# A change to a kernel

A Trainium2 kernel in raw Bass. Each change is traced through the code before it is run; then its result is given, and at the end why.

## The inputs

From the reference program:

~~~python
kernel_name = 'mk_xattn_ffn_d2_seqx_r8_412e62'
~~~

The reference program's inputs, by name, type and shape:

~~~text
x: float32 [8, 128, 256]
ctx_2048: float32 [8, 128, 256]
L0_xattn_encoding: float32 [2, 1, 1, 256, 8]
L0_xattn_Wq: float32 [128, 128]
L0_xattn_bq: float32 [128]
L0_xattn_Wk: float32 [128, 128]
L0_xattn_bk: float32 [128]
L0_xattn_Wv: float32 [128, 128]
L0_xattn_bv: float32 [128]
L0_xattn_Wm: float32 [128, 128]
L0_xattn_bm: float32 [128]
L0_ffn_router_weight: float32 [16, 256]
L0_ffn_e_bias: float32 [16]
L0_ffn_w_up: float32 [16, 256, 128]
L0_ffn_w_down: float32 [16, 128, 256]
L0_ffn_shared_up: float32 [256, 512]
L0_ffn_shared_down: float32 [512, 256]
L1_xattn_Wq: float32 [256, 256]
L1_xattn_Wk: float32 [256, 256]
L1_xattn_Wv: float32 [256, 256]
L1_ffn_W: float32 [256, 256]
L1_ffn_bias: float32 [256]
L1_ffn_rw1: float32 [64, 256]
L1_ffn_rb1: float32 [64]
L1_ffn_rw2: float32 [32, 64]
L1_ffn_rb2: float32 [32]
L1_ffn_A: float32 [16, 16, 256]
L1_ffn_B: float32 [16, 256, 16]
L1_ffn_gates: float32 [16]
~~~

## The kernel

This version passes the check below. Parts that the changes do not touch are left out, as marked.

~~~python
from contextlib import ExitStack
import numpy as np
import concourse.bass as bass
from concourse import mybir
F32 = mybir.dt.float32
BF16 = mybir.dt.bfloat16
I32 = mybir.dt.int32
ALU = mybir.AluOpType
ACT = mybir.ActivationFunctionType
AX_X = mybir.AxisListType.X
P = 128
NB = 8
D = 256
HD = 8
LN_EPS = 1e-5
RMS_EPS = 1e-6
SCALE = HD ** -0.5
# ... lines 18 to 20 left out
VROW = 40
QUADS = 4
# ... lines 23 to 34 left out
TILES = 2 * TOK // P + NE - 1
TILE_PAIRS = (TILES + 1) // 2
IN_DEPTH = 6
OUT_DEPTH = 4
CTX_PAIRS = NB // 2
class Steps:
    def __init__(self, eng, sem):
        self.eng, self.sem, self.base, self.n = eng, sem, 0, 0
    def then(self, ins):
        self.n += 1
        ins.then_inc(self.sem, 1)
        self.eng.wait_ge(self.sem, self.base + self.n)
# ... lines 47 to 51 left out
def build(nc, t, out):
    with ExitStack() as ctx:
        def sb(name, shape, dt=F32):
            return ctx.enter_context(nc.sbuf_tensor(name, shape, dt))
        def sem(name):
            return ctx.enter_context(nc.semaphore(name))
        psum = ctx.enter_context(nc.psum_tensor("psum", [P, 8, 512], F32))
# ... lines 59 to 64 left out
        ctx_all = sb("ctx_all", [P, NB, D])
# ... lines 66 to 85 left out
        vt = [sb(f"vt{i}", [P, 2, 16, VROW]) for i in range(2)]
# ... lines 87 to 104 left out
        before = sb("before", [P, P], BF16)
        ones16 = sb("ones16", [P, P], BF16)
        page_no = sb("page_no", [P, TILES, NE])
        earlier = sb("earlier", [P, 4, 4])
        beats = sb("beats", [P, 2, NB, 4, 4])
        zero_row = sb("zero_row", [P, D])
        pages = sb("pages", [P, 2, NE], I32)
        page_end = sb("page_end", [P, NE + 1])
        picked = sb("picked", [P, 2, NB, NE])
        slot_f = sb("slot_f", [P, 2 * NB])
        slots = sb("slots", [P, 2 * NB], I32)
        weight = sb("weight", [P, 2, NB])
        owner = sb("owner", [P, 2, TILES])
        inv_var = sb("inv_var", [P, NB])
        owner_i = sb("owner_i", [P, TILES], I32)
        hot_t = sb("hot_t", [P, NB, NE])
        top = [sb(f"top{i}", [P, NB]) for i in range(2)]
        top_i = sb("top_i", [P, NB])
        comb = sb("comb", [P, NB, NE])
# ... lines 124 to 129 stand in the diff
        ss = sb("ss", [P, 64])
        rs = sb("rs", [P, 64])
        qkn = sb("qkn", [P, 2, D])
        wd = sb("wd", [P, 2, 2 * D])
        wb = sb("wb", [P, 2, D])
        w1 = sb("w1", [P, 2, RH])
        w2 = sb("w2", [2 * RH, 2, NE])
        nrb1 = sb("nrb1", [2 * RH, 2])
        eh = sb("eh", [2 * RH, HALF // 2])
        zh = sb("zh", [2 * RH, HALF // 2])
        wxa = [sb(f"wxa{i}", [P, D]) for i in range(4)]
        wxaT = [sb(f"wxaT{i}", [P, 2, P]) for i in range(2)]
        scr = nc.dram_tensor("stack_scratch", (SETS, 2, P * 8, D), BF16, kind="Internal").ap()
        keys = nc.dram_tensor("key_scratch", (NB, P * 8, D), BF16, kind="Internal").ap()
        sorted_x = nc.dram_tensor("sorted_x", (TILES * P, D), F32, kind="Internal").ap()
        sorted_y = nc.dram_tensor("sorted_y", (TILES * P, D), F32, kind="Internal").ap()
        x_in = [sem(f"x_in{i}") for i in range(2)]
        w_in = sem("w_in")
# ... lines 148 to 152 left out
        misc_full = sem("misc_full")
# ... lines 154 to 156 left out
        pv_done = sem("pv_done")
# ... lines 158 to 208 left out
        k_rest = sem("k_rest")
# ... lines 210 to 212 left out
        k_fill = sem("k_fill")
        t_full = sem("t_full")
        t_done = sem("t_done")
        u_full = sem("u_full")
        w_done = sem("w_done")
        r_done = sem("r_done")
        s_done = sem("s_done")
        d_full = sem("d_full")
        y_out = sem("y_out")
        y_stored = [sem(f"y_stored{i}") for i in range(OUT_DEPTH)]
        gathered = [sem(f"gathered{i}") for i in range(NB)]
        xt_full = sem("xt_full")
        xt_free = sem("xt_free")
        wm_full = sem("wm_full")
        lg_full = sem("lg_full")
        lg_taken = sem("lg_taken")
        hot_ready = sem("hot_ready")
        rank_full = sem("rank_full")
# ... lines 231 to 237 stand in the diff
        roots_done = sem("roots_done")
        dve_step = sem("dve_step")
        pool_step = sem("pool_step")
        def misc(u):
            return psum[:, 4 + u % 3, :]
        def exp_buf(k):
            return psum[:, 2 * (k % 2):2 * (k % 2) + 2, :]
        def pv_bank(i):
            return psum[:, 6 + i, :]
        def ffn_x(b):
            return (qstk if b < NB // 2 else kstk)[2][:].rearrange("p k n -> p (k n)").bitcast(F32)[
                :, (b % 4) * D:(b % 4 + 1) * D]
        def f32_of(stack):
            return stack[:].rearrange("p k n -> p (k n)").bitcast(F32)
        def tile_x(n):
            k = n % IN_DEPTH
            return prob[k // 2][:, (k % 2) * 2 * D:(k % 2 + 1) * 2 * D]
        def tile_xT(n):
# ... lines 256 to 307 left out
        for use_ in PROLOGUE:
            PRO_AT[use_] = N_PRO
            N_PRO += banks_of(use_)
        A_AT, A_END = {}, N_PRO
        for b_ in range(NB):
            for spot_ in range(2 * PAIRS):
                for use_ in a_uses(b_, spot_):
                    A_AT[use_] = A_END
                    A_END += banks_of(use_)
        def first_use(start, uses, steps, flags, b):
            if isinstance(b, int):
                return start + sum(count(uses, steps, flags, x) for x in range(b))
            per = count(uses, steps, flags, 1)
            return start + count(uses, steps, flags, 0) - per + per * b
        CHUNK = NCH // 4
        FFN_IN = 16 * (2 * 4 + 2)
        B_EARLY = 6
        N_SHARED = NCH - NE
# ... lines 326 to 340 stand in the diff
            return 5 if use[0] in ("q", "dh", "dlg") or use in (("dxT", 1), ("dxT", 3), ("dxT", 5), ("dxT", 7)) else 4
        C_USES = (C_PRO + [(use_, home(use_)) for b_ in range(NB) for use_ in C_SLOTS[b_].values()]
                  + [(use_, home(use_)) for use_ in D_ORDER])
        C_ORDER = [use_ for use_, _ in C_USES]
        def c_bank(use):
            return psum[:, C_USES[C_ORDER.index(use)][1], :]
        def until(kinds, use):
            return len([x for x in C_ORDER[0:C_ORDER.index(use) + 1] if x[0] in kinds])
# ... lines 349 to 357 stand in the diff
        def wait_bank(eng, use):
            n = C_ORDER.index(use)
            for earlier_, bank_ in C_USES[0:n][::-1]:
# ... lines 361 to 366 stand in the diff
            return c_bank(use)[:, 0:D].rearrange("p (f n) -> p f n", f=2)
        def xt_bank(b):
            return psum[:, 4 + b % 2, :]
        wm_bank, lg_bank, rank_bank = psum[:, 6, 0:D], psum[:, 7, 0:NB * NE], psum[:, 6, 0:P + NE]
        def y_banks(y):
            return psum[:, 2:4, :] if y % 2 == 0 else psum[:, 4:6, :]
        def stack_rows(par, ten, half):
            return scr[par, ten].rearrange("(k r) n -> r k n", r=P)[:, 4 * half:4 * half + 4, :]
        def parts_count(b):
            return 96 * (b // SETS + 1) + 16 * (b % SETS == 0)
        def ones_of(eng, par):
            halves = vt[par][:].rearrange("m a (g t j) r -> m (a g) t j r", g=2, t=2)
            eng.memset(halves[:, :, 0, :, 24:25], 1.0)
            eng.memset(halves[:, :, 1, :, 17:18], 1.0).then_inc(pv_free, 1)
        def add_factors(eng):
            eng.tensor_tensor(qk[:], rope_ab[:, 0], rope_ab[:, 1], ALU.add).then_inc(qk_ready, 1)
        def take_rest(eng, par):
            eng.tensor_tensor(qk_rest[:], qk[:], parts[par][:, :, 0, :], ALU.subtract).then_inc(rest_done, 1)
        def take_third(eng, par, tens=slice(0, 2)):
            eng.tensor_tensor(parts[par][:, tens, 2, :], qk_rest[:, tens, :], parts[par][:, tens, 1, :], ALU.subtract
# ... lines 387 to 389 left out
        def _(sp):
# ... lines 391 to 397 left out
            sp.dma_start(ctx_all[:, 1, :], t["ctx"][1]).then_inc(ctx_in[1], 16)
# ... lines 399 to 475 left out
            for dst, name in ((wc[:], "wc"), (wd[:], "wd"), (wb[:], "wb"), (w1[:], "w1"), (w2[:], "w2"),
# ... lines 477 to 483 left out
            def keys_c_from_dram(b):
                sp.wait_ge(k_out[b], 48)
                if b >= SETS:
                    sp.wait_ge(st_full, NB * PAIRS + (b - SETS + 1) * C_STEPS)
# ... lines 488 to 513 left out
            sp.wait_ge(k_scaled, CTX_PAIRS)
# ... lines 515 to 517 left out
            for n in range(TILE_PAIRS):
                if n + IN_DEPTH < TILE_PAIRS:
# ... lines 520 to 524 left out
            for r in range(OUT_DEPTH):
                sp.wait_ge(y_stored[r], 16 * times_of(r, TILE_PAIRS, OUT_DEPTH))
# ... lines 527 to 552 left out
        def _(pe):
            def project(b, w, bank):
                src = xn[b % 2][:] if w == 0 else ctx_all[:, b, :]
# ... lines 556 to 558 left out
                last.then_inc(misc_full, 1)
            def values(b, bank):
                for mb in range(2):
                    last = nc.tensor.matmul(bank[:, mb * P:(mb + 1) * P], ctx_all[:, b, mb * P:(mb + 1) * P],
                                            wa[:, 4, :], start=True, stop=True)
                return last
            def max_scores(par, pair, u):
                for s in range(2):
# ... lines 567 to 573 left out
                    last.then_inc(misc_full, 1)
            def max_transpose(half, bank):
# ... lines 576 to 579 left out
                last.then_inc(misc_full, 1)
# ... lines 581 to 592 left out
            def pv(b, t):
# ... lines 594 to 598 left out
                for mb in range(2):
                    for j in range(4):
                        k, s = 2 * t + j // 2, j % 2
                        last = nc.tensor.matmul(
                            pv_bank(1)[32 * j:32 * j + 32, g * D:(g + 1) * D],
                            vt[b % 2][:, mb, 4 * t + j, 8:40] if low else vt[b % 2][:, mb, 4 * t + j, 0:32],
                            prob[(b * PAIRS + k) % 3][:, (2 * s + mb) * D:(2 * s + mb + 1) * D],
                            start=(low and mb == 0), stop=(not low and mb == 1), skip_group_check=True)
                last.then_inc(pv_done, 1)
# ... lines 608 to 619 left out
            nc.tensor.matmul(misc(0)[:, 0:1], wa[:, 5, :], cols[:, 4:5], start=True, stop=True).then_inc(misc_full, 1)
            for use in PROLOGUE[1:]:
                kind, b = use[0:2]
                u = PRO_AT[use]
                if u > 2 and kind != "max":
                    pe.wait_ge(misc_free, u - 2)
                if kind == "q":
                    pe.wait_ge(xn_ready, b + 1)
                    project(b, 0, misc(u))
                elif kind == "k":
                    pe.wait_ge(ctx_in[b], 16)
                    project(b, 2, misc(u))
                elif kind == "v":
                    values(0, misc(u)).then_inc(misc_full, 1)
                elif kind == "maxT":
# ... lines 635 to 642 left out
            def a_use(use, bank, u):
                kind, b = use[0:2]
                if kind != "max":
                    pe.wait_ge(misc_free, u - 2)
                if kind == "max":
# ... lines 648 to 650 left out
                elif kind == "q":
                    pe.wait_ge(xn_ready, b + 1)
                    project(b, 0, bank)
                elif kind == "k":
                    pe.wait_ge(ctx_rest, 16)
                    project(b, 2, bank)
                elif kind == "maxT":
                    pe.wait_ge(neg_done, 2 * b + use[2] + 1)
                    max_transpose(use[2], bank)
                else:
# ... lines 661 to 665 left out
                    last.then_inc(misc_full, 1)
            for b in range(NB):
                for spot in range(2 * PAIRS):
# ... lines 669 to 671 left out
                    elif spot % 2:
                        pass
                    elif step < PAIRS - 1:
                        scores(b, step + 1)
                    elif b + 1 < NB:
# ... lines 677 to 681 left out
            def transposes(blocks, bank):
                for n, blk in enumerate(blocks):
                    last = nc.tensor.transpose(bank[:, n * P:(n + 1) * P], blk, eye[:])
                last.then_inc(misc_full, 1)
            def up(c, g):
# ... lines 687 to 692 left out
                for f in range(2):
                    last = nc.tensor.matmul(psum[:, n % 2, :], wup[:, f, NE + g, :],
                                            xnT[:, f, c * HALF:(c + 1) * HALF], start=(f == 0), stop=(f == 1))
                last.then_inc(h_full, 1)
            def down(c, g):
                n = c * N_SHARED + g
                pe.wait_ge(a_done, n + 1)
                if n == 0:
                    pe.wait_ge(k_raw, CTX_PAIRS)
# ... lines 702 to 728 left out
            def turn_context(p):
# ... lines 730 to 733 left out
                for n in range(4):
                    last = nc.tensor.transpose(psum[:, 4 + p % 2, n * P:(n + 1) * P],
                                               ctx_all[:, 2 * p + n // 2, (n % 2) * P:(n % 2 + 1) * P], eye[:])
                last.then_inc(cT_full, 1)
            def project_keys(p):
                pe.wait_ge(cT_free, p + 1)
                for t_ in range(2):
                    for f in range(2):
                        last = nc.tensor.matmul(psum[:, p, t_ * D:(t_ + 1) * D],
                                                ctx_all[:, 2 * p + t_, f * P:(f + 1) * P], wc[:, f, D:2 * D],
                                                start=(f == 0), stop=(f == 1))
                last.then_inc(k_full, 1)
            def turn_keys(p):
                pe.wait_ge(k_scaled, p + 1)
                if p >= 2:
                    pe.wait_ge(k_rest, p - 1)
                else:
                    pe.wait_ge(y_free, 2)
                for n in range(4):
                    last = nc.tensor.transpose(psum[:, 4 + p % 2, n * P:(n + 1) * P], k_flat(p)[:, n * P:(n + 1) * P],
# ... lines 754 to 776 left out
            up(0, 0)
            up(0, 1)
            for n in range(2 * N_SHARED):
                down(n // N_SHARED, n % N_SHARED)
                if n + 2 < 2 * N_SHARED:
                    up((n + 2) // N_SHARED, (n + 2) % N_SHARED)
            def turn_rows(blocks, bank):
                for n, blk in enumerate(blocks):
                    last = nc.tensor.transpose(bank[:, n * P:(n + 1) * P], blk, eye[:])
                last.then_inc(misc_full, 1)
            def halves_of(buf):
                return [buf[:, f * P:(f + 1) * P] for f in range(2)]
            def project_queries(g, t_):
                for f in range(2):
                    last = nc.tensor.matmul(c_bank(("q", g))[:, t_ * D:(t_ + 1) * D], xT1[:, t_, f, :], wc[:, f, 0:D],
                                            start=(f == 0), stop=(f == 1))
                return last
            def c_use(use, done=0):
                kind, n = use
# ... lines 796 to 807 stand in the diff
                    wait_freed(pe, ("xT", n))
                    for t_ in range(done, len(GROUPS[n])):
                        last = project_queries(n, t_)
                    last.then_inc(misc_full, 1)
                elif kind == "qT":
                    wait_freed(pe, ("q", n))
                    turn_rows([x for t_ in range(len(GROUPS[n])) for x in halves_of(qkn[:, t_])], bank)
                elif kind == "o":
                    pe.wait_ge(o3_ready, NB + n + 1)
                    turn_rows(halves_of(o3), bank)
                elif kind == "dxT":
                    pe.wait_ge(xn_ready, 3 * NB + n + 1)
                    turn_rows(halves_of(xn[n % 2]), bank)
                elif kind == "dh":
                    wait_freed(pe, ("dxT", 4 * n + 3))
                    for s in range(2):
                        cols_of = slice(n * HALF + s * D, n * HALF + s * D + D)
                        for f in range(2):
                            last = nc.tensor.matmul(bank[RH * s:RH * s + RH, 0:D], w1[:, f, :], xnT[:, f, cols_of],
                                                    start=(f == 0), stop=(f == 1))
                    last.then_inc(misc_full, 1)
                else:
                    wait_freed(pe, ("dh", n))
                    for j in range(4):
                        last = nc.tensor.matmul(bank[:, j * NE:(j + 1) * NE], eh[:, (j % 2) * P:(j % 2 + 1) * P],
                                                w2[:, j // 2, :], start=True, stop=True)
                    last.then_inc(misc_full, 1)
            def scores_c(b, par, k, first=False):
                if not first:
                    pe.wait_ge(exp_done, NB * PAIRS + b * C_STEPS + k)
                if k % 2 == 0:
                    pe.wait_ge(stack_c[par][k // 2], 32 * (b // SETS + 1))
                for pp in range(2):
                    for ch in range(2):
                        for s in range(2):
                            at, rows = 2 * pp + ch, slice(ROWS * s, ROWS * s + ROWS)
                            last = nc.tensor.matmul(exp_buf(k)[:, s, at * P:(at + 1) * P],
                                                    kstk[par][rows, 2 * k + pp, ch * P:(ch + 1) * P],
                                                    qstk[par][rows, 2 * k + pp, ch * P:(ch + 1) * P],
                                                    start=True, stop=True)
                last.then_inc(st_full, 1)
            def pv_c(b, par, k):
# ... lines 850 to 856 stand in the diff
                        h = 4 * pp + j
                        at = 4 * (j % 2) + 2 * pp + j // 2
                        last = nc.tensor.matmul(pv_bank(b % 2)[32 * j:32 * j + 32, k * P:(k + 1) * P],
                                                v[:, 8 * k + h, 0:32] if pp else v[:, 8 * k + h, 8:40],
                                                prob[k % 2][:, at * P:(at + 1) * P],
                                                start=(pp == 0), stop=(pp == 1), skip_group_check=True)
                last.then_inc(pv_done, 1)
            def turn(n):
                pe.wait_ge(tile_in[n % IN_DEPTH], 16 * times_of(n % IN_DEPTH, n + 1, IN_DEPTH))
                if n >= 2:
                    pe.wait_ge(t_done, n - 1)
                for t_ in range(len(tiles_of(n))):
                    for f in range(2):
                        last = nc.tensor.transpose(psum[:, 6 + n % 2, (2 * t_ + f) * P:(2 * t_ + f + 1) * P],
                                                   tile_x(n)[:, (2 * t_ + f) * P:(2 * t_ + f + 1) * P], eye[:])
                last.then_inc(t_full, 1)
            def tile_up(n):
                pe.wait_ge(t_done, n + 1)
# ... lines 875 to 877 left out
                for t_ in range(len(tiles_of(n))):
                    for f in range(2):
                        last = nc.tensor.matmul(psum[:, n % 2, t_ * P:(t_ + 1) * P],
# ... lines 881 to 884 left out
            def tile_down(n, experts):
# ... lines 886 to 888 left out
                for t_, tile in enumerate(tiles_of(n)):
                    w = wdn[:, bass.ds(experts[tile], 1), :].rearrange("p o d -> p (o d)")
                    last = nc.tensor.matmul(psum[:, 2 + n % 2, t_ * D:(t_ + 1) * D],
                                            act2[n % 2][:, t_ * P:(t_ + 1) * P], w, start=True, stop=True)
                last.then_inc(d_full, 1)
            pe.wait_ge(lg_taken, 1)
            pe.wait_ge(slots_ready, 1)
            turn(0)
            turn(1)
            pe.wait_ge(owner_ready, 1)
            experts = owners_on(mybir.EngineType.PE)
            tile_up(0)
            pe.wait_ge(y_free, 1)
            for n in range(TILE_PAIRS):
                if n + 2 < TILE_PAIRS:
                    turn(n + 2)
                if n + 1 < TILE_PAIRS:
                    tile_up(n + 1)
                tile_down(n, experts)
# ... lines 908 to 915 stand in the diff
                    wait_freed(pe, ("xT", 2))
                    project_queries(2, 0)
                c_use(use, done=int(use == ("q", 2)))
            wait_freed(pe, ("qT", 1))
            scores_c(0, 0, 0)
            def slot_c(b):
                for spot in range(2 * C_STEPS):
                    step = spot // 2
                    if spot % 2:
                        pv_c(b, b % 2, step)
                    elif step < C_STEPS - 1:
                        scores_c(b, b % SETS, step + 1)
                    elif b + 1 < NB:
                        scores_c(b + 1, (b + 1) % SETS, 0)
                    if spot in C_SLOTS[b]:
                        c_use(C_SLOTS[b][spot])
            for b in range(NB):
                slot_c(b)
            def wide(b):
                if b >= 4:
                    pe.wait_ge(result, b - 3)
                for f in range(2):
                    last = nc.tensor.matmul(psum[:, b % 4, :], xnT[:, f, b * P:(b + 1) * P], wd[:, f, :],
                                            start=(f == 0), stop=(f == 1))
                last.then_inc(wide_done, 1)
            def flip_wxa(b):
# ... lines 942 to 944 left out
                for f in range(2):
                    last = nc.tensor.transpose(psum[:, 6 + b % 2, f * P:(f + 1) * P], wxa[b % 4][:, f * P:(f + 1) * P],
                                               eye[:])
                last.then_inc(wt_full, 1)
            def delta(b):
                pe.wait_ge(wt_done, b + 1)
                for f in range(2):
                    last = nc.tensor.matmul(psum[:, b % 4, 0:D], wxaT[b % 2][:, f, :], wb[:, f, :],
                                            start=False, stop=(f == 1), skip_group_check=True)
                last.then_inc(delta_done, 1)
            pe.wait_ge(exp_done, NB * (PAIRS + C_STEPS) + 1)
            wide(0)
            c_use(("dxT", 4))
            c_use(("dxT", 5))
            c_use(("o", 7))
            wide(1)
            c_use(("dxT", 6))
            wide(2)
            c_use(("dxT", 7))
            wide(3)
            c_use(("dh", 1))
# ... lines 966 to 969 left out
            c_use(("dlg", 1))
# ... lines 971 to 983 left out
        def _(act):
# ... lines 985 to 988 left out
            def first_parts(b):
# ... lines 990 to 992 left out
                nc.scalar.copy(parts[b % 2][:, :, 0, :], qk[:]).then_inc(hi_done, 1)
            def second_parts(b):
                act.wait_ge(rest_done, b + 1)
                nc.scalar.copy(parts[b % 2][:, :, 1, :], qk_rest[:]).then_inc(mid_done, 1)
            def take_values(b):
                u = A_AT["v+wm", b - 1]
                act.wait_ge(misc_full, u + 1)
                if b >= 2:
                    act.wait_ge(pv_done, QUADS * (b - 1))
                nc.scalar.copy(vt[b % 2][:, :, :, 8:16], misc(u)[:, 0:D].rearrange("m (a h d) -> m a h d", a=2, d=HD)
                               ).then_inc(v_taken, 1)
            act.dma_start(cols[:], t["cols"]).then_inc(w_in, 16)
            act.dma_start(ctx_all[:, 0, :], t["ctx"][0]).then_inc(ctx_in[0], 16)
            act.dma_start(eye[:], t["eye"]).then_inc(eye_in, 16)
            act.dma_start(eye16[:], t["eye16"]).then_inc(eye_in, 16)
            act.dma_start(ctx_all[:, 2, :], t["ctx"][2]).then_inc(ctx_in[2], 16)
# ... lines 1009 to 1023 left out
            act.dma_start(ctx_all[:, 3:NB, :], t["ctx"].rearrange("b p d -> p b d")[:, 3:NB, :]).then_inc(ctx_rest, 16)
# ... lines 1025 to 1040 left out
            def activate(c, g):
                n = c * N_SHARED + g
                act.wait_ge(h_full, n + 1)
                nc.scalar.activation(rel[n % 2][:], psum[:, n % 2, :], ACT.Relu).then_inc(relu_done, 1)
                act.wait_ge(relu_done, n + 1)
                nc.scalar.activation(act2[n % 2][:], rel[n % 2][:], ACT.Square).then_inc(a_done, 1)
            def take_x(b):
                act.wait_ge(xt_full, b + 1)
                nc.scalar.copy(xnT[:, :, b * P:(b + 1) * P], xt_bank(b)[:, 0:D].rearrange("p (f n) -> p f n", f=2)
# ... lines 1050 to 1054 left out
            def square_keys(p):
                act.wait_ge(k_full, p + 1)
                nc.scalar.activation(k_squares(p), psum[:, p, :], ACT.Square).then_inc(k_squared, 1)
                nc.scalar.copy(k_flat(p), psum[:, p, :]).then_inc(k_raw, 1)
            def keys_hi(p):
# ... lines 1060 to 1062 left out
                nc.scalar.copy(k_parts(p)[:, :, 0, :], psum[:, 4 + p % 2, :].rearrange("p (t n) -> p t n", t=2)
                               ).then_inc(k_hi, 1)
            def keys_mid(p):
                act.wait_ge(k_rest, p + 1)
                nc.scalar.copy(k_parts(p)[:, :, 1, :], qk_rest[:]).then_inc(k_mid, 1)
            def take_weights(n):
                if n >= 2:
                    act.wait_ge(u_full, n - 1)
                for t_, tile in enumerate(tiles_of(n)):
                    w = wup[:, :, bass.ds(experts[tile], 1), :].rearrange("p f o i -> p f (o i)")
                    last = nc.scalar.copy(tile_w(n, t_).rearrange("p (f i) -> p f i", f=2), w)
                last.then_inc(w_done, 1)
            for p in range(CTX_PAIRS):
                act.wait_ge(cT_full, p + 1)
                nc.scalar.copy(ctx_all[:, 2 * p:2 * p + 2, :].rearrange("p t n -> p (t n)"), psum[:, 4 + p % 2, :]
# ... lines 1078 to 1080 left out
            square_keys(CTX_PAIRS - 1)
# ... lines 1082 to 1088 left out
            for n in range(TILE_PAIRS):
                if 2 <= n + 1 < TILE_PAIRS:
# ... lines 1091 to 1093 left out
                nc.scalar.activation(rel[n % 2][:, 0:wide], psum[:, n % 2, 0:wide], ACT.Relu).then_inc(r_done, 1)
# ... lines 1095 to 1100 left out
            def squares(g):
                use, wide = ("q", g), D * len(GROUPS[g])
                wait_filled(act, use)
                if g >= 2:
                    wait_freed(act, ("q", g - 1))
                at = D * (g == 1)
                nc.scalar.activation(sq[:, at:at + wide], c_bank(use)[:, 0:wide], ACT.Square).then_inc(sq_done, 1)
            def first_parts_c(g):
                use, n = ("qT", g), len(GROUPS[g])
                wait_filled(act, use)
                if g < 2:
                    act.wait_ge(parts_out[g], parts_count(NB - 2 + g))
                else:
                    for b in GROUPS[g - 2]:
                        act.wait_ge(parts_c[b], 48)
                nc.scalar.copy(parts[g % 2][:, 0:n, 0, :], c_bank(use)[:, 0:n * D].rearrange("p (t n) -> p t n", t=n)
                               ).then_inc(hi_done, 1)
            def second_parts_c(g):
                n = len(GROUPS[g])
# ... lines 1120 to 1131 stand in the diff
                nc.scalar.copy(xT1[:, 0:n].rearrange("p t f n -> p (t f n)"), c_bank(use)[:, 0:n * D]
                               ).then_inc(x_copied, 1)
            def take_x_d(n):
                use = ("dxT", n)
                wait_filled(act, use)
                nc.scalar.copy(xnT[:, :, n * P:(n + 1) * P], turned_bank(use)).then_inc(x_copied, 1)
            def center(b):
                act.wait_ge(mean_ready, b - 3)
                nc.scalar.activation(xn[b % 2][:], xall[:, b, :], ACT.Identity, bias=nmean[:, b:b + 1]
                                     ).then_inc(xn_ready, 1)
            def silu_exp(c):
                use = ("dh", c)
                wait_filled(act, use)
                nc.scalar.activation(zh[:], c_bank(use)[:, 0:D], ACT.Identity, bias=nrb1[:, 0:1])
                nc.scalar.activation(eh[:], c_bank(use)[:, 0:D], ACT.Exp, bias=nrb1[:, 1:2], scale=-1.0
                                     ).then_inc(eh_done, 1)
# ... lines 1148 to 1154 stand in the diff
            squares(1)
            first_parts_c(0)
            second_parts_c(0)
            take_x_c(2)
            first_parts_c(1)
            second_parts_c(1)
            squares(2)
            def slot_c(b):
                for k in range(C_STEPS):
                    act.wait_ge(st_full, NB * PAIRS + b * C_STEPS + k + 1)
                    nc.scalar.activation(prob[k % 2][:], exp_buf(k).rearrange("p a n -> p (a n)"), ACT.Exp,
                                         scale=SCALE).then_inc(exp_done, 1)
                    if k == 0:
                        if b in (1, 3):
                            for x in GROUPS[3 + b // 3]:
                                center(x)
                        if b == 1:
# ... lines 1172 to 1182 stand in the diff
                        if b in (2, 4):
                            first_parts_c(3 + b // 4)
                        if b == 5:
                            take_x_d(0)
                            take_x_d(1)
                    if k == 3:
                        if b == 0:
                            first_parts_c(2)
                        if b in (1, 3):
                            squares(3 + b // 3)
                        if b in (2, 4):
                            second_parts_c(3 + b // 4)
                        if b == 5:
                            take_x_d(2)
                            take_x_d(3)
            for b in range(NB):
                slot_c(b)
            def take_wxa(b):
# ... lines 1201 to 1203 left out
                nc.scalar.copy(wxaT[b % 2][:], psum[:, 6 + b % 2, 0:D].rearrange("p (f n) -> p f n", f=2)
# ... lines 1205 to 1210 left out
            gap_exp(1)
# ... lines 1212 to 1214 left out
        def _(pool):
# ... lines 1216 to 1236 left out
            nc.gpsimd.memset(vt[1][:], 0.0).then_inc(init, 1)
# ... lines 1238 to 1243 left out
            def divide(b):
# ... lines 1245 to 1248 left out
                o = o2[:].rearrange("p (n g t d) -> p g n t d", g=2, t=2, d=HD)
                by = den[:].rearrange("p (g n t) -> p g n t", g=2, t=2)
                for g in range(2):
                    last = nc.gpsimd.tensor_tensor(
                        o[:, g], cells[:, g, :, 0:2 * HD].rearrange("p n (t d) -> p n t d", d=HD),
                        by[:, g].unsqueeze(3).broadcast_to((P, 8, 2, HD)), ALU.mult)
# ... lines 1255 to 1304 left out
            for p in range(CTX_PAIRS):
# ... lines 1306 to 1311 left out
            def normalize_d(n):
                if n in (0, 4):
                    pool.wait_ge(roots_done, 1 + n // 4)
                if n >= 2:
                    wait_filled(pool, ("dxT", n - 2))
                else:
                    wait_freed(pool, ("xT", 4))
                nc.gpsimd.tensor_scalar(xn[n % 2][:], xall[:, n, :], nmean[:, n:n + 1], rstd[:, n:n + 1],
                                        ALU.add, ALU.mult).then_inc(xn_ready, 1)
            for r in range(OUT_DEPTH):
                pool.wait_ge(y_stored[r], 16 * times_of(r, TILE_PAIRS, OUT_DEPTH))
            for b in range(6):
                gather(b)
            third_c(0)
            for b in (6, 7):
                gather(b)
            def add_experts(b):
                pool.wait_ge(gathered[b], 32)
                for k in range(2):
                    steps.then(nc.gpsimd.tensor_scalar(gather_buf(b, k), gather_buf(b, k), weight[:, k, b:b + 1], 1.0,
                                                       ALU.mult, ALU.mult))
# ... lines 1333 to 1348 stand in the diff
            steps = Steps(dve, dve_step)
            def rsqrt(o, var, scale, eps, n, work=None):
                v, a = work or (rs_v[:, 0:n], rs_a[:, 0:n])
                steps.then(nc.vector.tensor_scalar(v, var, scale * ROOT_GAIN ** 2,
                                                   eps if not isinstance(eps, float) else eps * ROOT_GAIN ** 2,
                                                   ALU.mult, ALU.add))
                steps.then(nc.vector.tensor_scalar(o.bitcast(I32), v.bitcast(I32), -0.5, float(RSQRT_GUESS),
                                                   ALU.mult, ALU.add))
                roots_rest(o, v, a)
            def roots(o, v, a):
                steps.then(nc.vector.tensor_scalar(o.bitcast(I32), v.bitcast(I32), -0.5, float(RSQRT_GUESS),
                                                   ALU.mult, ALU.add))
                roots_rest(o, v, a)
            def roots_rest(o, v, a):
                for gain in (1.0, STEP_GAIN):
                    steps.then(nc.vector.tensor_tensor(a, o, v, ALU.mult))
                    steps.then(nc.vector.tensor_tensor(a, a, o, ALU.mult))
                    steps.then(nc.vector.scalar_tensor_tensor(out=a, in0=a, scalar=-10 / 3 * gain, in1=a,
# ... lines 1367 to 1398 left out
            def take_values(par, bank):
                return nc.vector.tensor_copy(vt[par][:, :, :, 8:16],
                                             bank[:, 0:D].rearrange("m (a h d) -> m a h d", a=2, d=HD))
# ... lines 1402 to 1411 left out
            def flip(b):
                dve.wait_ge(pv_done, b * QUADS + QUADS)
                nc.vector.transpose(pvT[:], pv_bank(1)).then_inc(pv_free, 1)
                dve.wait_ge(pv_free, b + 3)
                nc.vector.reciprocal(den[:].rearrange("p (x t) -> p x t", t=2),
                                     pvT[:].rearrange("p (x r) -> p x r", r=32)[:, :, 2 * HD:2 * HD + 2]
# ... lines 1418 to 1421 left out
            steps.then(nc.vector.memset(vt[0][:], 0.0))
# ... lines 1423 to 1433 left out
            for use in PROLOGUE:
                kind, b = use[0:2]
                u = PRO_AT[use]
                dve.wait_ge(misc_full, u + 1)
                if kind == "cb":
                    nc.vector.tensor_scalar(cb[:], misc(u)[:, 0:1], cols[:, 5:6], None, ALU.add).then_inc(misc_free, 1)
                elif kind == "v":
                    take_values(0, misc(u)).then_inc(misc_free, 1)
                elif kind == "max":
                    row_max(use[2], 0, misc(u))
                    dve.wait_ge(misc_full, u + 2)
                    row_max(use[2], 1, misc(u + 1))
                elif kind == "maxT":
                    take_maxT(0, misc(u))
                else:
                    if b and kind == "k":
                        dve.wait_ge(qk_ready, b + 1)
                    factors(int(kind == "k"), misc(u))
                    if (kind, b) == ("q", 0):
# ... lines 1453 to 1462 left out
                    if (kind, b) == ("q", 1):
# ... lines 1464 to 1466 left out
            def a_use(use, bank, u):
                kind, b = use[0:2]
                dve.wait_ge(misc_full, u + 1)
                if kind == "max":
# ... lines 1471 to 1473 left out
                    dve.wait_ge(misc_full, u + 2)
                    row_max(use[2], 1, misc(u + 1))
                elif kind == "q":
                    dve.wait_ge(qk_ready, b + 1)
                    factors(0, bank)
                elif kind == "k":
                    factors(1, bank)
                elif kind == "maxT":
# ... lines 1482 to 1619 left out
            def take_turned(n):
                dve.wait_ge(t_full, n + 1)
                nc.vector.tensor_copy(used(tile_xT(n), n), used(psum[:, 6 + n % 2, :], n)).then_inc(t_done, 1)
            def take_tile_y(n):
# ... lines 1624 to 1626 left out
                nc.vector.tensor_copy(used(tile_y(n), n), used(psum[:, 2 + n % 2, :], n)).then_inc(y_out, 1)
# ... lines 1628 to 1636 left out
            def attend_norm(first, n, added=False):
                if added:
                    pass
                elif first < 4:
# ... lines 1641 to 1656 left out
            def heads(v):
                return v.rearrange("n (h d) -> n h d", d=HD)
# ... lines 1659 to 1662 left out
            def scale_keys(p):
                dve.wait_ge(k_raw, p + 1)
                nc.vector.tensor_tensor(heads(k_flat(p)), heads(k_flat(p)), rope_ab[:, 0, 0, 64 * p:64 * p + 64
                                        ].unsqueeze(2).broadcast_to((P, 64, HD)), ALU.mult).then_inc(k_scaled, 1)
            def rest_keys(p):
# ... lines 1668 to 1670 left out
                nc.vector.tensor_tensor(qk_rest[:], psum[:, 4 + p % 2, :].rearrange("p (t n) -> p t n", t=2),
                                        k_parts(p)[:, :, 0, :], ALU.subtract).then_inc(k_rest, 1)
            def root_queries(g):
# ... lines 1674 to 1678 left out
                for t_, b in enumerate(blocks):
                    last = nc.vector.tensor_scalar(rs_v[:, 32 * t_:32 * t_ + 32], ss[:, 32 * t_:32 * t_ + 32],
                                                   ROOT_GAIN ** 2 / HD, eps_v[:, b:b + 1], ALU.mult, ALU.add)
                steps.then(last)
                roots(rs[:, 0:n], rs_v[:, 0:n], rs_a[:, 0:n])
                nc.vector.tensor_tensor(heads(qkn[:].rearrange("n t c -> n (t c)")[:, 0:8 * n]), heads(c_bank(use)[:, 0:8 * n]),
                                        rs[:, 0:n].unsqueeze(2).broadcast_to((P, n, HD)), ALU.mult
                                        ).then_inc(misc_free, 1)
            def rest_queries(g):
                use, n = ("qT", g), len(GROUPS[g])
                dve.wait_ge(hi_done, NB + g + 1)
                dve.wait_ge(lo_done, NB + g)
                if g == 0:
                    dve.wait_ge(k_lo, CTX_PAIRS)
                nc.vector.tensor_tensor(qk_rest[:, 0:n, :], c_bank(use)[:, 0:n * D].rearrange("p (t n) -> p t n", t=n),
                                        parts[g % 2][:, 0:n, 0, :], ALU.subtract).then_inc(misc_free, 1)
            def add_attended(b):
                use = ("o", b)
                wait_filled(dve, use)
                nc.vector.tensor_tensor(rows_of(b), c_bank(use)[:, 0:D], rows_of(b), ALU.add).then_inc(misc_free, 1)
                wait_freed(dve, use)
                steps.then(bn_stats_of(b, 1))
            def divide_c(b):
                dve.wait_ge(pv_done, NB * QUADS + (b + 1) * C_STEPS)
# ... lines 1703 to 1705 left out
                steps.then(nc.vector.reciprocal(den[:].rearrange("p (x t) -> p x t", t=2),
                                                cells[:, :, 2 * HD:2 * HD + 2]))
                for i in range(2):
                    last = nc.vector.tensor_tensor(
                        o2[:, i * P:(i + 1) * P].rearrange("p (n g t d) -> p g n t d", n=4, t=2, d=HD),
                        cells[:, 8 * i:8 * i + 8, 0:2 * HD].rearrange("p (g n) (t d) -> p g n t d", g=2, d=HD),
                        den[:, 16 * i:16 * i + 16].rearrange("p (g n t) -> p g n t", g=2, t=2).unsqueeze(4
                            ).broadcast_to((P, 2, 4, 2, HD)), ALU.mult)
# ... lines 1714 to 1721 left out
            for p in range(CTX_PAIRS - 1):
                reduce_keys(p)
            steps.then(reduce_keys(CTX_PAIRS - 1))
            rsqrt(rope_ab[:, 0, 0, :], rope_ab[:, 0, 1, :], 1.0 / HD, RMS_EPS, D, (qk[:, 0, :], qk[:, 1, :]))
            for p in range(CTX_PAIRS):
                scale_keys(p)
            add_shared(0)
            for n in range(TILE_PAIRS + 2):
                if n < TILE_PAIRS:
# ... lines 1731 to 1755 left out
            def hidden(c):
                use = ("dh", c)
# ... lines 1758 to 1761 left out
            def picks_of(c):
                use = ("dlg", c)
# ... lines 1764 to 1767 left out
                nc.vector.tensor_tensor(lg, c_bank(use)[:, 0:4 * NE].rearrange("p (b e) -> p b e", e=NE), row[0], ALU.add
# ... lines 1769 to 1818 left out
            def weigh(b):
# ... lines 1820 to 1822 left out
                nc.vector.tensor_tensor(wxa[b % 4][:].rearrange("p (e r) -> p e r", e=NE),
                                        psum[:, b % 4, D:2 * D].rearrange("p (e r) -> p e r", e=NE),
# ... lines 1825 to 1827 left out
            def finish(b):
                dve.wait_ge(delta_done, b + 1)
                nc.vector.tensor_tensor(xall[:, b, :], psum[:, b % 4, 0:D], xall[:, b, :], ALU.add
# ... lines 1831 to 1833 left out
            wait_filled(dve, ("dxT", 5))
# ... lines 1835 to 1851 left out
def layouts(inp):
    a = {k: np.asarray(v) for k, v in inp.items()}
    half, p4, s, d = np.meshgrid(np.arange(2), np.arange(4), np.arange(2), np.arange(HD), indexing="ij")
# ... lines 1855 to 1857 left out
    k_, s_, d_ = np.meshgrid(np.arange(PAIRS), np.arange(2), np.arange(HD), indexing="ij")
    v0 = (16 * d_ + 8 * (k_ // 4) + 4 * s_ + k_ % 4).ravel()
    j_, g_, e_ = np.meshgrid(np.arange(4), np.arange(4), np.arange(HD), indexing="ij")
# ... lines 1861 to 1868 left out
    enc = a["L0_xattn_encoding"].reshape(2, D, HD)
# ... lines 1870 to 1879 left out
    ch, hf, pm, sm, dm = np.meshgrid(np.arange(2), np.arange(2), np.arange(4), np.arange(2), np.arange(HD), indexing="ij")
    hd = 16 * hf + 4 * (2 * ch + sm) + pm
    q1, kv1 = (HD * hd + dm).ravel(), (2 * (HD * hd + dm)).ravel()
    pr, cv, sv, dv = np.meshgrid(np.arange(PAIRS), np.arange(2), np.arange(2), np.arange(HD), indexing="ij")
    v1 = (2 * (HD * (16 * (pr // 4) + 4 * (2 * cv + sv) + pr % 4) + dv) + 1).ravel()
    wkv = np.concatenate([a["L1_xattn_Wk"], a["L1_xattn_Wv"]], axis=0)
    wc = blocks(np.concatenate([a["L1_xattn_Wq"][q1].T, wkv[kv1].T, wkv[v1].T], axis=1))
# ... lines 1887 to 1892 left out
    t = {"wr": blocks(a["L0_ffn_router_weight"].T), "rows": np.broadcast_to(row, (P, row.size)),
         "wup": np.concatenate([up, s_up], axis=2), "wdn": np.concatenate([dn, s_dn], axis=1),
         "wc": wc, "wd": blocks(np.concatenate([a["L1_ffn_W"].T, wA], axis=1)), "wb": blocks(wB),
# ... lines 1896 to 1899 left out
def kernel(**inputs):
# ... lines 1901 to 1904 left out
    t = {k[3:]: nc.dram_tensor(k, v.shape, mybir.dt.from_np(v.dtype), kind="ExternalInput").ap()
         for k, v in arrays.items()}
    out = nc.dram_tensor("out_0", (NB, P, D), F32, kind="ExternalOutput").ap()
    build(nc, t, out)
    return run_bass_kernel_spmd(nc, [arrays], core_ids=[0]).results[0]["out_0"]
~~~

## The check

Each version is built for the chip and then run in the instruction-level simulator with its race detector on. The run must end, and the outputs must be finite and agree with the reference within bounds. A version can fail by a data race, a semaphore race, a deadlock, NaN or inf, wrong values, a read of memory that it has not written, or a refusal by the build. The simulator fills memory that was never written with NaN and refuses most reads of bytes that still belong to an earlier tile. The race detector takes semaphore waits and drains, with what follows from them, as order. Queue order serves between TensorE's matmuls and transposes, except in the row-tile case below; on another engine it does not order a compute instruction's write after an earlier compute instruction's read, whatever the distance. It also counts as data races, when nothing orders them, two engines on one PSUM bank and 32-partition quadrant, reads included; two matmuls from different row tiles of one tiling mode into one bank and quadrant; and two Pool instructions in which different Q7 cores both read or both write the same 16 partitions, the cores being counted from each operand's start partition. A wait on an engine's compute instruction covers its earlier compute instructions. Most reads of SBUF or PSUM bytes last written under another tensor's name are refused, padding included.

## Change 1, to the kernel above

~~~diff
--- before.py
+++ after.py
@@ -124,6 +124,7 @@
         rel = [sb(f"rel{i}", [P, HALF]) for i in range(2)]
         act2 = [sb(f"act2{i}", [P, HALF]) for i in range(2)]
         wc = sb("wc", [P, 2, 3 * D])
+        v_flat = sb("v_flat", [P, NB - 2, D])
         eps_v = sb("eps_v", [P, NB])
         xT1 = sb("xT1", [P, 2, 2, P])
         sq = sb("sq", [P, 2 * D])
@@ -231,7 +232,9 @@
         k_raw = sem("k_raw")
         slots_ready = sem("slots_ready")
         weights_ready = sem("weights_ready")
+        v_full = sem("v_full")
         v_copied = sem("v_copied")
+        vt_filled = sem("vt_filled")
         x_copied = sem("x_copied")
         mean_ready = sem("mean_ready")
         experts_added = sem("experts_added")
@@ -326,15 +329,15 @@
         B_END = A_END
         C_STEPS = 4
         GROUPS = [(0,), (1,), (2, 3), (4, 5), (6, 7)]
-        C_PRO = [(("v", 0), 4), (("xT", 0), 6), (("q", 0), 5), (("xT", 1), 7), (("q", 1), 4), (("qT", 0), 0),
+        C_PRO = [(("xT", 0), 6), (("q", 0), 5), (("xT", 1), 7), (("q", 1), 4), (("qT", 0), 0),
                  (("xT", 2), 6), (("qT", 1), 1), (("q", 2), 5)]
-        C_SLOTS = {0: {0: ("v", 1), 5: ("qT", 2)},
-                   1: {0: ("v", 2), 2: ("xT", 3), 3: ("o", 0), 5: ("q", 3)},
-                   2: {0: ("v", 3), 3: ("qT", 3), 5: ("o", 1)},
-                   3: {0: ("v", 4), 2: ("xT", 4), 3: ("o", 2), 5: ("q", 4)},
-                   4: {0: ("v", 5), 3: ("qT", 4), 5: ("o", 3)},
-                   5: {0: ("v", 6), 2: ("dxT", 0), 3: ("dxT", 1), 4: ("o", 4), 5: ("dxT", 2), 6: ("dxT", 3), 7: ("dh", 0)},
-                   6: {0: ("v", 7), 4: ("o", 5), 5: ("dlg", 0)},
+        C_SLOTS = {0: {5: ("qT", 2)},
+                   1: {2: ("xT", 3), 3: ("o", 0), 5: ("q", 3)},
+                   2: {3: ("qT", 3), 5: ("o", 1)},
+                   3: {2: ("xT", 4), 3: ("o", 2), 5: ("q", 4)},
+                   4: {3: ("qT", 4), 5: ("o", 3)},
+                   5: {2: ("dxT", 0), 3: ("dxT", 1), 4: ("o", 4), 5: ("dxT", 2), 6: ("dxT", 3), 7: ("dh", 0)},
+                   6: {4: ("o", 5), 5: ("dlg", 0)},
                    7: {5: ("o", 6)}}
         D_ORDER = [("dxT", 4), ("dxT", 5), ("o", 7), ("dxT", 6), ("dxT", 7), ("dh", 1), ("dlg", 1)]
         def home(use):
@@ -349,9 +352,7 @@
         def wait_filled(eng, use):
             eng.wait_ge(misc_full, B_END + C_ORDER.index(use) + 1)
         def wait_freed(eng, use):
-            if use[0] == "v":
-                eng.wait_ge(v_copied, until(("v",), use))
-            elif use[0] in ("xT", "dxT"):
+            if use[0] in ("xT", "dxT"):
                 eng.wait_ge(x_copied, until(("xT", "dxT"), use))
             else:
                 eng.wait_ge(misc_free, B_END + until(("q", "qT", "o", "dh", "dlg"), use))
@@ -361,6 +362,10 @@
                 if bank_ == C_USES[n][1]:
                     wait_freed(eng, earlier_)
                     break
+        def v_bank(b):
+            return psum[:, 4 + b // 2, (b % 2) * D:(b % 2 + 1) * D]
+        def vt_values(b):
+            return vt[b % 2][:].rearrange("m a h r -> m (a h) r")[:, :, 8:16]
         def group_of(b):
             return [g for g, blocks in enumerate(GROUPS) if b in blocks][0]
         def turned_bank(use):
@@ -796,12 +801,7 @@
                 bank = c_bank(use)
                 if not done:
                     wait_bank(pe, use)
-                if kind == "v":
-                    for f in range(2):
-                        last = nc.tensor.matmul(bank[:, 0:D], ctx_all[:, n, f * P:(f + 1) * P], wc[:, f, 2 * D:3 * D],
-                                                start=(f == 0), stop=(f == 1))
-                    last.then_inc(misc_full, 1)
-                elif kind == "xT":
+                if kind == "xT":
                     pe.wait_ge(xn_ready, 2 * NB + GROUPS[n][-1] + 1)
                     turn_rows([x for b in GROUPS[n] for x in halves_of(xn[b % 2])], bank)
                 elif kind == "q":
@@ -850,7 +850,10 @@
                 pe.wait_ge(exp_done, NB * PAIRS + b * C_STEPS + k + 2)
                 if k == 0:
                     pe.wait_ge(pv_free, NB + b + 1)
-                    wait_freed(pe, ("v", b))
+                    if b < 2:
+                        pe.wait_ge(v_copied, b + 1)
+                    else:
+                        pe.wait_ge(vt_filled, b - 1)
                 v = vt[par][:].rearrange("m a h r -> m (a h) r")
                 for pp in range(2):
                     for j in range(4):
@@ -908,8 +911,16 @@
                 if n in (1, 2, 5, 8):
                     turn_keys({1: 0, 2: 1, 5: 2, 8: 3}[n])
             pe.wait_ge(k_rest, CTX_PAIRS)
+            pe.wait_ge(k_rest, CTX_PAIRS)
+            pe.wait_ge(t_done, TILE_PAIRS)
+            for b in range(NB):
+                for f in range(2):
+                    last = nc.tensor.matmul(v_bank(b), ctx_all[:, b, f * P:(f + 1) * P], wc[:, f, 2 * D:3 * D],
+                                            start=(f == 0), stop=(f == 1))
+                last.then_inc(v_full, 1)
             pe.wait_ge(r_done, TILE_PAIRS)
             pe.wait_ge(y_out, TILE_PAIRS)
+            pe.wait_ge(v_copied, NB)
             for use, _ in C_PRO:
                 if use == ("qT", 1):
                     wait_bank(pe, ("q", 2))
@@ -1120,12 +1131,11 @@
                 wait_freed(act, ("qT", g))
                 nc.scalar.copy(parts[g % 2][:, 0:n, 1, :], qk_rest[:, 0:n, :]).then_inc(mid_done, 1)
             def take_values_c(b):
-                use = ("v", b)
-                wait_filled(act, use)
-                if b >= 2:
-                    act.wait_ge(pv_done, NB * QUADS + (b - 1) * C_STEPS)
-                nc.scalar.copy(vt[b % 2][:].rearrange("m a h r -> m (a h) r")[:, :, 8:16],
-                               c_bank(use)[:, 0:D].rearrange("m (h d) -> m h d", d=HD)).then_inc(v_copied, 1)
+                act.wait_ge(v_full, b + 1)
+                if b < 2:
+                    nc.scalar.copy(vt_values(b), v_bank(b).rearrange("m (h d) -> m h d", d=HD)).then_inc(v_copied, 1)
+                else:
+                    nc.scalar.copy(v_flat[:, b - 2, :], v_bank(b)).then_inc(v_copied, 1)
             def take_x_c(g):
                 use, n = ("xT", g), len(GROUPS[g])
                 wait_filled(act, use)
@@ -1148,7 +1158,8 @@
             def gap_exp(c):
                 act.wait_ge(gap_done, c + 1)
                 nc.scalar.activation(top_i[:, 0:4], top_i[:, 0:4], ACT.Exp).then_inc(egap_done, 1)
-            take_values_c(0)
+            for b in range(NB):
+                take_values_c(b)
             take_x_c(0)
             squares(0)
             take_x_c(1)
@@ -1172,11 +1183,8 @@
                             second_parts_c(2)
                         if b == 6:
                             silu_exp(0)
-                    if k == 1:
-                        if b + 1 < NB:
-                            take_values_c(b + 1)
-                        if b == 7:
-                            gap_exp(0)
+                    if k == 1 and b == 7:
+                        gap_exp(0)
                     if k == 2:
                         if b in (1, 3):
                             take_x_c(3 + b // 3)
@@ -1333,16 +1341,29 @@
                 steps.then(nc.gpsimd.tensor_tensor(gather_buf(b, 0), gather_buf(b, 0), gather_buf(b, 1), ALU.add))
                 nc.gpsimd.tensor_tensor(xall[:, b, :], gather_buf(b, 0), xall[:, b, :], ALU.add
                                         ).then_inc(experts_added, 1)
+            def fill_values(b):
+                pool.wait_ge(v_copied, NB)
+                pool.wait_ge(pv_done, NB * QUADS + (b - 1) * C_STEPS)
+                nc.gpsimd.tensor_copy(vt_values(b), v_flat[:, b - 2, :].rearrange("m (h d) -> m h d", d=HD)
+                                      ).then_inc(vt_filled, 1)
             pool.wait_ge(weights_ready, 1)
             third_c(1)
             add_experts(4)
             add_experts(5)
             third_c(2)
+            fill_values(2)
             add_experts(6)
             add_experts(7)
+            fill_values(3)
             third_c(3)
+            fill_values(4)
+            fill_values(5)
             third_c(4)
-            for n in range(NB - 1):
+            fill_values(6)
+            for n in range(4):
+                normalize_d(n)
+            fill_values(7)
+            for n in range(4, NB - 1):
                 normalize_d(n)
         @block.vector
         def _(dve):
~~~

### Trace

1. The hunks in order.
- New SBUF tensor `v_flat`, [128, 6, 256] fp32, 6144 bytes per partition.
- New semaphores `v_full`, `vt_filled`.
- All `("v", n)` uses leave `C_PRO` and `C_SLOTS`; `misc_full` positions shift.
- `wait_freed` loses its `"v"` branch.
- `v_bank(b)` is `psum[:, 4 + b // 2, (b % 2) * D:(b % 2 + 1) * D]`; `vt_values(b)` is columns 8:16 of `vt[b % 2]`.
- `c_use` loses the `"v"` matmuls.
- `pv_c` waits on `v_copied` (b < 2) or `vt_filled`.
- TensorE gains eight value projections into banks 4 to 7 after waits on `k_rest` and `t_done`, then waits `v_copied >= NB` before `C_PRO`.
- `take_values_c` waits `v_full >= b + 1` and copies to `vt` (b < 2) or `v_flat`.
- ScalarE runs all eight copies before `take_x_c(0)`.
- The copies leave ScalarE's `slot_c`.
- Pool gains `fill_values(2..7)` between its existing calls.

2. Bank map. With D = 256 and 512 fp32 per bank: b = 0 is bank 4, columns 0:256; b = 1 is bank 4, columns 256:512; b = 2, 3 share bank 5; b = 4, 5 bank 6; b = 6, 7 bank 7. Every output spans 128 partitions, so all four quadrants. In the version before, each `("v", n)` held its bank alone and `wait_bank` preceded the matmuls.

3. Does anything keep ScalarE's read of block 0 apart from TensorE's write of block 1? The TensorE loop is:
`last = nc.tensor.matmul(v_bank(b), ...)` for f = 0, 1, then `last.then_inc(v_full, 1)`, with no wait inside the loop.
Trip b = 0 writes bank 4, columns 0:256, and raises `v_full` to 1. Trip b = 1 writes bank 4, columns 256:512, and raises it to 2.
ScalarE: `act.wait_ge(v_full, b + 1)` for b = 0 needs only 1, then `nc.scalar.copy(vt_values(0), v_bank(0)...)` reads bank 4.
The wait covers TensorE's instructions up to trip 0. The matmuls of trip 1 come later and are not covered. In the other direction, trip 1 waits on nothing from this copy: `pe.wait_ge(v_copied, NB)` stands after the whole loop.

4. Could an earlier ScalarE wait cover all eight trips? That needs a wait, before `take_values_c(0)`, on something that follows TensorE's trip 1. After the loop TensorE blocks on `v_copied >= 8`, which only these copies raise, and its only increment after trip 1 and before that block is `v_full` itself. The sole printed waiter on `v_full` is `take_values_c`, and the name is new, so no unseen line uses it. No chain through another engine can therefore carry trip 1 to the copy of block 0. The read and the write are unordered on every schedule.

5. Do disjoint columns help? The Trainium skill, "PSUM — Partial Sum Buffer", states that two engines on one bank and quadrant collide even at disjoint columns, and that guarding is by bank and quadrant, not by address. The check counts two engines on one bank and quadrant as a data race. The pattern repeats: copy 2 (`v_full >= 3`) against trip 3 in bank 5, copy 4 against trip 5 in bank 6, copy 6 (`v_full >= 7`) against trip 7 in bank 7. The odd copies are covered: copy 7 waits for 8, the last write. This is a bank conflict, first met at bank 4.

6. Written-bits. Trip 1's `start=True` clears the bits of bank 4, not the data, and trip 0's group has ended by then, since matmuls complete in program order. Each group opens with `start=(f == 0)` and closes before the next opens. The sums are right.

7. Earlier users of banks 4 to 7 before the new matmuls. Banks 6 and 7 are read by `take_turned`, which raises `t_done`; `pe.wait_ge(t_done, TILE_PAIRS)` covers the last. Banks 4 and 5 hold `turn_keys` output, read by `keys_hi` on ScalarE and `rest_keys` on VectorE. `pe.wait_ge(k_rest, CTX_PAIRS)` with value 4 covers `rest_keys(3)`. `rest_keys` reads `k_parts(p)[:, :, 0, :]`, written by `keys_hi`; its waits are left out. The duplicated `k_rest` wait repeats a met value.

8. Banks after the projections. `("xT", 0)` in bank 6, `("q", 0)` in 5, `("xT", 1)` in 7 and `("q", 1)` in 4 now have no earlier use in `C_USES` for `wait_bank`. `pe.wait_ge(v_copied, NB)` precedes them all, so the eight reads are finished first.

9. Removed waits. The old `take_values_c` had `wait_filled` and, for b >= 2, `pv_done >= 32 + (b - 1) * 4`. The latter moves into `fill_values`. The old copy of block 1 sat after an `st_full` wait in `slot_c(0)`; it now writes `vt[1]` earlier. Its last readers are the `pv` matmuls of the first phase, earlier on TensorE than trip 1, so `v_full >= 2` covers them. The removed `wait_bank` calls for `("v", n)` went with their matmuls; `until` and `wait_filled` derive from `C_ORDER`, and the positions of `wait_filled` shift on both sides alike.

10. `v_flat` and `fill_values`. Writers: copies b = 2..7 fill rows 0..5 wholly. Reader: Pool after `v_copied >= 8`. Both operands are SBUF, fp32, [128, 32, 8], starting at partition 0, legal for Pool. For b = 2 it waits `pv_done >= 36`, the end of `pv_c(0, ...)`, last reader of `vt[0]`; for b = 7, `pv_done >= 56`, the end of block 5, reader of `vt[1]`. `pv_c(2)` waits `vt_filled >= 1`, `pv_c(7)` waits for 6, the count of fills. Pool raises it in order 2..7, so each value names one fill.

11. Cycles. `fill_values(3)` needs `pv_done >= 40` (block 1) and precedes `third_c(3)`, whose group (4, 5) is prepared in slots 1 and 2. `fill_values(5)` needs block 3 done and precedes `third_c(4)`, needed for block 6. `add_experts(6)` and `(7)` follow `fill_values(2)` and feed `center` at ScalarE slot 3. `normalize_d(0..3)` precede `fill_values(7)`: they feed `("dxT", 0..3)` in slot 5, before `pv_c(5, 3)` raises `pv_done` to 56, so that order has no cycle. `fill_values(6)` needs 52, reached in slot 4. The body of `third_c` is left out. On ScalarE the copies need only TensorE's loop, whose `k_rest` and `t_done` waits concern the tile phase. No printed cycle appears.

12. Space. SBUF grows by 6144 bytes per partition and two semaphores are added; several allocations are left out, so neither total can be formed.

13. Weighing. The unordered pair of step 3, ScalarE's read of bank 4 after `v_full >= 1` against TensorE's trip 1 into the same bank and quadrants, exists on every schedule and precedes all of the new Pool work. No refusal or deadlock follows from the printed lines. The run is expected to stop on a PSUM bank conflict reported as a data race.

Verdict before the run: it fails with a data race (chance of passing: 4 in 100).

### Result

The version failed with a data race.

~~~text
PsumBankConflict: PSUM bank conflict (core 0): Activation READ(psum) and the earlier PE WRITE(psum) both use PSUM bank 4, partitions 0-31, and nothing orders them: the earlier instruction is PE instruction #1160 and engine Activation is only synchronized with PE instructions through #1158.
Prior Instruction I-2394 :  PE Matmult out=[dt.float32@psum_set+2304:[[4096, 128], [1, 256]]] in=[dt.float32@wc_set+1280:[[1536, 128], [1, 256]], dt.float32@ctx_all_set+384:[[2048, 128], [1, 128]]] start_tensor_calc=False stop_tensor_calc=True tile_size=(128, 128) tile_position=(0, 0)  update:S[v_full]++1
Current Instruction I-3913 : ACT TensorCopy wait:S[v_full]>=1 out=[dt.float32@vt0_set+8:[[1280, 128], [40, 32], [1, 8]]] in=[dt.float32@psum_set+2048:[[4096, 128], [1, 256]]]  update:S[v_copied]++1
~~~

## Trying a fix

Steps 3 and 5 found this fault. The message's `PE instruction #1160` is block 1's last matmul at `psum_set+2304`; the Activation copy at `psum_set+2048` has only `v_full>=1`, which reaches #1158. Each copy must wait for both projections in its bank.

~~~diff
--- before.py
+++ after.py
@@ -1132,5 +1132,5 @@
                 nc.scalar.copy(parts[g % 2][:, 0:n, 1, :], qk_rest[:, 0:n, :]).then_inc(mid_done, 1)
             def take_values_c(b):
-                act.wait_ge(v_full, b + 1)
+                act.wait_ge(v_full, 2 * (b // 2) + 2)
                 if b < 2:
                     nc.scalar.copy(vt_values(b), v_bank(b).rearrange("m (h d) -> m h d", d=HD)).then_inc(v_copied, 1)
~~~

The waits become 2, 2, 4, 4, 6, 6, 8, 8, so every copy follows both blocks written to its bank, while later matmuls use other banks. TensorE raises `v_full` to 8 before it waits on `v_copied`, so no cycle arises. No memory or semaphore is added. The remaining risk is a fault hidden by the first: an earlier tenant of `vt`, or the Pool order around left-out waits. The printed counts agree, which favours a pass. Chance of passing: 82 in 100.

The patched version passed the check.

The pass confirms that pairing the waits orders each copy after both blocks of its bank; the one changed line was tested alone, though not on a chip. It cures the fault with no more order than this bank map needs. The "must" of the try is too strict: the other direction would also order the pair, with TensorE waiting for the even block's copy before it writes the odd block; that was not run. It gives up the overlap of an even block's copy with the next block's projection. The same line mends all four banks. The ordering risks named in the forecast did not show.

## Why change 1 failed

The rule comes from the check, and the Trainium skill, "PSUM — Partial Sum Buffer", agrees: two engines on one bank and quadrant need order, whatever the columns. Before the change each `("v", n)` had its bank alone, and `wait_bank` held the next use until `v_copied` showed the copy done.

On a chip an overlap would raise `PSUM_COLLISION`, status 1004, with wrong reads (not run on a chip).

The trace in hindsight. Step 3 decided it, and steps 4 and 5 hold: no chain orders the pair, and disjoint columns do not help. Step 7 rested on the left-out waits of `rest_keys`, step 11 on the left-out body of `third_c`, and step 12 could form no total. The failing version was built and run, which settles the space doubt. The patched version differs from it only in the one `v_full` wait and passes, so in the simulator the doubts of steps 7 and 11 close too.

To carry over. When several matmul results are packed into one PSUM bank and a per-result semaphore releases the reader, check whether TensorE's next write enters the same bank and quadrant before the read is done; disjoint columns do not separate them.
